# How TensorE signals completion in the per-tile transposes, Gram, layer-one and batched upper-layer helpers

A Trainium2 kernel in raw Bass, reviewed for correctness before it was run.

## The reference

~~~python
import numpy as np
import jax
import jax.numpy as jnp
def _softmax(x, axis=-1):
    return jax.nn.softmax(x, axis=axis)
def _gelu(x):
    return jax.nn.gelu(x, approximate=True)
def _silu(x):
    return jax.nn.silu(x)
def _sigmoid(x):
    return jax.nn.sigmoid(x)
def _layernorm(x, axis=-1, eps=1e-05):
    m = jnp.mean(x, axis=axis, keepdims=True)
    v = jnp.var(x, axis=axis, keepdims=True)
    return (x - m) / jnp.sqrt(v + eps)
def _scatter_add(tgt, idx, src, axis=0):
    return tgt.at[idx].add(src)
def _segment_sum(src, seg, n):
    return jax.ops.segment_sum(src, seg, n)
kernel_name = 'mk_rec_standalone_d1_rec_r8_5958ae'
def setup_inputs(seed: int=0):
    np.random.seed(seed)
    _w = jnp.asarray
    def _rec_inputs():
        import jax
        import jax.numpy as jnp
        _rk = jax.random.key(seed)
        r_dense = -0.00338568 + 1.0005 * jax.random.normal(jax.random.fold_in(_rk, 1), (2048, 13), jnp.float32)
        r_sparse_idx = jnp.stack([jax.random.randint(jax.random.fold_in(jax.random.fold_in(_rk, 2), 0), (2048,), 2, 12500, jnp.int32), jax.random.randint(jax.random.fold_in(jax.random.fold_in(_rk, 2), 1), (2048,), 1, 99999, jnp.int32), jax.random.randint(jax.random.fold_in(jax.random.fold_in(_rk, 2), 2), (2048,), 0, 12500, jnp.int32), jax.random.randint(jax.random.fold_in(jax.random.fold_in(_rk, 2), 3), (2048,), 5, 12500, jnp.int32), jax.random.randint(jax.random.fold_in(jax.random.fold_in(_rk, 2), 4), (2048,), 20, 99993, jnp.int32), jax.random.randint(jax.random.fold_in(jax.random.fold_in(_rk, 2), 5), (2048,), 0, 99993, jnp.int32), jax.random.randint(jax.random.fold_in(jax.random.fold_in(_rk, 2), 6), (2048,), 2, 99999, jnp.int32), jax.random.randint(jax.random.fold_in(jax.random.fold_in(_rk, 2), 7), (2048,), 2, 99995, jnp.int32), jax.random.randint(jax.random.fold_in(jax.random.fold_in(_rk, 2), 8), (2048,), 0, 99999, jnp.int32), jax.random.randint(jax.random.fold_in(jax.random.fold_in(_rk, 2), 9), (2048,), 2, 99986, jnp.int32), jax.random.randint(jax.random.fold_in(jax.random.fold_in(_rk, 2), 10), (2048,), 4, 99999, jnp.int32), jax.random.randint(jax.random.fold_in(jax.random.fold_in(_rk, 2), 11), (2048,), 15, 99999, jnp.int32), jax.random.randint(jax.random.fold_in(jax.random.fold_in(_rk, 2), 12), (2048,), 0, 99989, jnp.int32), jax.random.randint(jax.random.fold_in(jax.random.fold_in(_rk, 2), 13), (2048,), 5, 99990, jnp.int32), jax.random.randint(jax.random.fold_in(jax.random.fold_in(_rk, 2), 14), (2048,), 2, 99996, jnp.int32), jax.random.randint(jax.random.fold_in(jax.random.fold_in(_rk, 2), 15), (2048,), 3, 99994, jnp.int32), jax.random.randint(jax.random.fold_in(jax.random.fold_in(_rk, 2), 16), (2048,), 0, 99998, jnp.int32), jax.random.randint(jax.random.fold_in(jax.random.fold_in(_rk, 2), 17), (2048,), 13, 99998, jnp.int32), jax.random.randint(jax.random.fold_in(jax.random.fold_in(_rk, 2), 18), (2048,), 10, 12498, jnp.int32), jax.random.randint(jax.random.fold_in(jax.random.fold_in(_rk, 2), 19), (2048,), 0, 99999, jnp.int32), jax.random.randint(jax.random.fold_in(jax.random.fold_in(_rk, 2), 20), (2048,), 0, 99995, jnp.int32), jax.random.randint(jax.random.fold_in(jax.random.fold_in(_rk, 2), 21), (2048,), 1, 99998, jnp.int32), jax.random.randint(jax.random.fold_in(jax.random.fold_in(_rk, 2), 22), (2048,), 1, 99997, jnp.int32), jax.random.randint(jax.random.fold_in(jax.random.fold_in(_rk, 2), 23), (2048,), 2, 99989, jnp.int32), jax.random.randint(jax.random.fold_in(jax.random.fold_in(_rk, 2), 24), (2048,), 6, 12500, jnp.int32), jax.random.randint(jax.random.fold_in(jax.random.fold_in(_rk, 2), 25), (2048,), 2, 99995, jnp.int32)], axis=1)
        return (r_dense, r_sparse_idx)
    r_dense, r_sparse_idx = _rec_inputs()
    def _L0_rec_setup():
        import jax, jax.numpy as jnp
        import numpy as np
        B, NF, D, V, NDENSE = (2048, 26, 64, 12500, 13)
        key = jax.random.key(seed)
        ks = jax.random.split(key, 16)
        s = 0.05
        return {'dense': jax.random.normal(ks[0], (B, NDENSE), jnp.float32), 'sparse_idx': jax.random.randint(ks[1], (B, NF), 0, V), 'emb_tables': jax.random.normal(ks[2], (NF, V, D), jnp.float32) * s, 'dw1': jax.random.normal(ks[3], (NDENSE, D), jnp.float32) * s, 'db1': jnp.zeros((D,), jnp.float32), 'dw2': jax.random.normal(ks[4], (D, D), jnp.float32) * s, 'db2': jnp.zeros((D,), jnp.float32), 'ow1': jax.random.normal(ks[5], ((NF + 1) * D + NF * (NF + 1) // 2, 512), jnp.float32) * s, 'ob1': jnp.zeros((512,), jnp.float32), 'ow2': jax.random.normal(ks[6], (512, 256), jnp.float32) * s, 'ob2': jnp.zeros((256,), jnp.float32), 'ow3': jax.random.normal(ks[7], (256, 128), jnp.float32) * s, 'ob3': jnp.zeros((128,), jnp.float32), 'ow4': jax.random.normal(ks[8], (128, 1), jnp.float32) * s, 'ob4': jnp.zeros((1,), jnp.float32)}
    _L0_rec_all = _L0_rec_setup()
    _L0_rec_in = {k: v for k, v in _L0_rec_all.items() if k in ('emb_tables', 'dw1', 'db1', 'dw2', 'db2', 'ow1', 'ob1', 'ow2', 'ob2', 'ow3', 'ob3', 'ow4', 'ob4')}
    del _L0_rec_all
    return {'r_dense': r_dense, 'r_sparse_idx': r_sparse_idx, 'L0_rec_emb_tables': _L0_rec_in['emb_tables'], 'L0_rec_dw1': _L0_rec_in['dw1'], 'L0_rec_db1': _L0_rec_in['db1'], 'L0_rec_dw2': _L0_rec_in['dw2'], 'L0_rec_db2': _L0_rec_in['db2'], 'L0_rec_ow1': _L0_rec_in['ow1'], 'L0_rec_ob1': _L0_rec_in['ob1'], 'L0_rec_ow2': _L0_rec_in['ow2'], 'L0_rec_ob2': _L0_rec_in['ob2'], 'L0_rec_ow3': _L0_rec_in['ow3'], 'L0_rec_ob3': _L0_rec_in['ob3'], 'L0_rec_ow4': _L0_rec_in['ow4'], 'L0_rec_ob4': _L0_rec_in['ob4']}
def reference(r_dense, r_sparse_idx, L0_rec_emb_tables, L0_rec_dw1, L0_rec_db1, L0_rec_dw2, L0_rec_db2, L0_rec_ow1, L0_rec_ob1, L0_rec_ow2, L0_rec_ob2, L0_rec_ow3, L0_rec_ob3, L0_rec_ow4, L0_rec_ob4):
    import jax
    import jax.numpy as jnp
    def _L0_rec_ref(dense, sparse_idx, emb_tables, dw1, db1, dw2, db2, ow1, ob1, ow2, ob2, ow3, ob3, ow4, ob4):
        import jax, jax.numpy as jnp
        import numpy as np
        B, NF, D, V, NDENSE = (2048, 26, 64, 12500, 13)
        h = jax.nn.relu(dense @ dw1 + db1)
        dense_emb = jax.nn.relu(h @ dw2 + db2)
        f_ids = jnp.arange(emb_tables.shape[0])[None, :]
        sparse_emb = emb_tables[f_ids, sparse_idx]
        emb = jnp.concatenate([dense_emb[:, None, :], sparse_emb], axis=1)
        inter = jnp.einsum('bfd,bgd->bfg', emb, emb)
        iu0, iu1 = jnp.triu_indices(emb.shape[1], k=1)
        pairs = inter[:, iu0, iu1]
        z = jnp.concatenate([emb.reshape(emb.shape[0], -1), pairs], axis=1)
        z = jax.nn.relu(z @ ow1 + ob1)
        z = jax.nn.relu(z @ ow2 + ob2)
        z = jax.nn.relu(z @ ow3 + ob3)
        return z @ ow4 + ob4
    y = _L0_rec_ref(r_dense, r_sparse_idx, L0_rec_emb_tables, L0_rec_dw1, L0_rec_db1, L0_rec_dw2, L0_rec_db2, L0_rec_ow1, L0_rec_ob1, L0_rec_ow2, L0_rec_ob2, L0_rec_ow3, L0_rec_ob3, L0_rec_ow4, L0_rec_ob4)
    return y
_drawn_inputs = setup_inputs
def setup_inputs(seed=0):
    import zlib
    import numpy as np
    out = dict(_drawn_inputs(seed))
    spreads = {'L0_rec_db1': (0.0, 0.1),
     'L0_rec_db2': (0.0, 0.1),
     'L0_rec_ob1': (0.0, 0.1),
     'L0_rec_ob2': (0.0, 0.1),
     'L0_rec_ob3': (0.0, 0.1)}
    factors = {}
    for name, (base, spread) in spreads.items():
        noise = np.random.default_rng([zlib.crc32(name.encode()), seed]).standard_normal(out[name].shape)
        drawn = base * np.exp(spread * noise) if base else spread * noise
        out[name] = jnp.asarray(drawn.astype(out[name].dtype))
    for name, factor in factors.items():
        out[name] = (out[name] * factor).astype(out[name].dtype)
    return out
~~~

## The kernel before

This version passed the check below.

Parts that the change does not touch are left out, as marked.

~~~python
from contextlib import ExitStack
import numpy as np
import concourse.bass as bass
from concourse import mybir
F32 = mybir.dt.float32
I32 = mybir.dt.int32
U8 = mybir.dt.uint8
U32 = mybir.dt.uint32
ALU = mybir.AluOpType
ACT = mybir.ActivationFunctionType
P = 128
GROUPS = [(0, 4), (4, 8), (8, 12), (12, 13)]
BATCHES = [(0, 4), (4, 8), (8, 12), (12, 14), (14, 15), (15, 16)]
LAST = BATCHES[-1][0]
SP_OWN = [2, 5, 7, 9, 11, 13, 15]
HELD = 32
ACT_OWN = [6, 10, 14]
ACT_ROWS = 16
OWN = SP_OWN + ACT_OWN
LAST_GROUPS = [(0, 4), (4, 8), (8, 10), (10, 12), (12, 13)]
def kernel_body(
    nc: bass.Bass,
# ... lines 23 to 38 left out
):
    ND, B = dense_t.shape
    D = dw1.shape[1]
    H1, H2, H3 = ow1.shape[1], ow2.shape[1], ow3.shape[1]
    TILES = B // P
    NF = idx.shape[2]
    NP = NF // 2
    SLOTS = NF + 1
    NDELTA = (SLOTS - 1) // 2
    NPAIR = SLOTS * NDELTA
    QUAD = 32
    PC = 3
    PR = ow1_pairs.shape[0] // PC
    M1, M2 = H1 // P, H2 // P
    CHUNK = 512
    RING = 4
    NG = len(GROUPS)
    N = max(b - a for a, b in BATCHES) * P
    SETS = P // QUAD
    HALF = QUAD // 2
    GCOLS = SETS * SLOTS
    assert PR * PC >= NPAIR + 1 and PR <= P and 2 * D == P and H3 == P and H1 == CHUNK and GROUPS[-1][1] == NP
    assert TILES == BATCHES[-1][1] == 16
    with ExitStack() as ctx:
        def sb(name, shape, dt=F32):
            return ctx.enter_context(nc.sbuf_tensor(name, shape, dt))
        def psum(name, shape):
            return ctx.enter_context(nc.psum_tensor(name, shape, F32))
        def sem(name):
            return ctx.enter_context(nc.semaphore(name))
# ... lines 69 to 85 left out
        pairs_b = [sb(f"pairs_b{i}", [P, PC * PR]) for i in range(2)]
        pairs = [sb(f"pairs{i}", [PR, PC, P]) for i in range(2)]
        dense_sb = sb("dense_sb", [ND, B])
        dense_h = sb("dense_h", [D, B])
# ... lines 90 to 93 left out
        w1d_sb = sb("w1d_sb", [D, H1])
        w1p_sb = sb("w1p_sb", [PR, PC, H1])
        w2_sb = sb("w2_sb", [P, M1, H2])
        w3_sb = sb("w3_sb", [P, M2, H3])
        w4_sb = sb("w4_sb", [P, 1])
        bias_sb = sb("bias_sb", [P, 6])
        ident_sb = sb("ident_sb", [P, P])
        h1 = [sb(f"h1_{i}", [P, H1]) for i in range(2)]
        h1t = [sb(f"h1t{i}", [P, M1, N]) for i in range(2)]
        h2 = sb("h2", [P, M2, N])
        h3 = sb("h3", [P, N])
        y = sb("y", [1, B])
        OB2, OB3, DB1, DB2, OB4 = 0, M2, M2 + 1, M2 + 2, M2 + 3
        first_in = sem("first_in")
        idx_in = sem("idx_in")
# ... lines 109 to 129 left out
        slots_dve = sem("slots_dve")
        gram_done = sem("gram_done")
        gram_copied = sem("gram_copied")
        gram_turned = sem("gram_turned")
        gram_ext = sem("gram_ext")
        pairs_picked = sem("pairs_picked")
        pairs_turned = sem("pairs_turned")
        pairs_in = sem("pairs_in")
        l1_done = sem("l1_done")
        h1_ready = sem("h1_ready")
        h1_turned = sem("h1_turned")
        h1t_ready = sem("h1t_ready")
        l2_done = sem("l2_done")
        l3_done = sem("l3_done")
        l4_done = sem("l4_done")
        upper_out = sem("upper_out")
        last_two = sem("last_two")
        last_moved = sem("last_moved")
        last_low = sem("last_low")
        last_high = sem("last_high")
        last_pairs_in = [sem(f"last_pairs_in{c}") for c in range(PC)]
        last_ext = sem("last_ext")
        last_l1 = sem("last_l1")
        last_h1 = sem("last_h1")
        last_l2 = sem("last_l2")
        last_h2 = [sem(f"last_h2_{k}") for k in range(M2)]
        last_l3 = sem("last_l3")
        last_h3 = sem("last_h3")
# ... lines 158 to 173 left out
        def out_count(stage):
            return 4 * stage[0] + stage[1] + 1
        def upper_ps(b, s):
            if b == 3 and s < 2:
                return gram_ps[:, 2 + s, :]
            if b == 4:
                return l1_ps[0][:] if s == 1 else gram_ps[:, 3, :]
            return tr_ps[:, 1, :]
        def last_ps(s):
            return l1_ps[0][:] if s == 1 else tr_ps[:, 0 if s == 2 else 1, :]
        def two_ps(h, part):
            return ((tr_ps[:, 1, :], gram_ps[:, 3, :]), (l1_ps[0][:], tr_ps[:, 0, :]))[h][part]
        def two_move(h, part, q):
            rows_q = slice(q * QUAD, (q + 1) * QUAD)
            n = HALF // 2
            src = two_ps(h, part)[rows_q, 0:n * 2 * SLOTS].rearrange("p (j c g) -> p j c g", c=2, g=SLOTS)[:, :, q - 2, :]
            dst = gram_ps[rows_q, h, part * n * QUAD:(part + 1) * n * QUAD].rearrange(
                "p (j g) -> p j g", g=QUAD)[:, :, 0:SLOTS]
            return dst, src
        def last_turned(c):
            return (tr_ps[0:PR, 0, 0:P], tr_ps[0:PR, 1, 0:P], l1_ps[0][0:PR, 0:P])[c]
        def pair_of(t, k):
            return own[:, OWN.index(t), :] if t in OWN and k == NP - 1 else emb[:, t % RING, k, :]
        def landed(t, n):
# ... lines 198 to 211 left out
        def _(sp):
            sp.dma_start(first_sb[:], first).then_inc(first_in, 16)
            sp.dma_start(ident_sb[:], ident).then_inc(ident_in, 16)
            sp.dma_start(w1d_sb[:], ow1[0:D, :]).then_inc(w1d_in, 16)
            for n, (a, b) in enumerate(GROUPS):
                sp.dma_start(w1_sb[:, a:b, :], w1_dram[:, a:b, :]).then_inc(w1_in[n], 16)
            sp.dma_start(own_raw[:], own_idx).then_inc(own_in, 16)
            sp.dma_start(w1p_sb[:], ow1_pairs.rearrange("(c r) n -> r c n", r=PR)).then_inc(w1p_in, 16)
            sp.wait_ge(own_rows, 1)
            for first_row in range(0, P, HELD):
                fetch(sp, mybir.EngineType.SP, first_row, first_row + HELD)
            sp.dma_start(w2_sb[:], ow2.rearrange("(k p) n -> p k n", p=P)).then_inc(w234_in, 16)
            sp.dma_start(w3_sb[:], ow3.rearrange("(k p) n -> p k n", p=P)).then_inc(w234_in, 16)
            sp.dma_start(w4_sb[:], ow4).then_inc(w234_in, 16)
            for first_row in range(P, len(SP_OWN) * P, HELD):
                fetch(sp, mybir.EngineType.SP, first_row, first_row + HELD)
# ... lines 228 to 235 left out
        def _(pool):
            for t in range(TILES):
                pool.wait_ge(rows_in, min(t, 1) + 1)
                for n, (a, b) in enumerate(GROUPS):
                    if t >= 1:
                        if n == 0:
                            pool.wait_ge(transposed, t * NG - 2)
                            if t >= 2:
                                pool.wait_ge(h1_turned, t - 1)
                        elif n == 2:
                            pool.wait_ge(transposed, t * NG + 1)
                            pool.wait_ge(gram_done, 2 * t)
                        elif n == 3:
                            pool.wait_ge(transposed, t * NG + 2)
                    for c in range(2 * a, 2 * b):
                        if t >= 1 and c == 4:
                            pool.wait_ge(transposed, t * NG)
                        elif t >= 1 and c == 12:
                            pool.wait_ge(gram_done, 2 * t - 1)
                        elif t >= 1 and c == 20:
                            pool.wait_ge(pairs_turned, t)
                        if t in OWN and c == NF - 1:
                            continue
                        pool.indirect_dma_start(
                            out=pair_of(t, c // 2)[:, c % 2 * D:(c % 2 + 1) * D], out_offset=None, in_=table,
                            in_offset=bass.IndirectOffsetOnAxis(ap=rows[:, t, c:c + 1], axis=0),
                        ).then_inc(last_gathered[(c // 2 - a) // 2] if t == LAST and n == 2 else gathered[t % RING][n], 16)
        @block.vector
        def _(dve):
# ... lines 265 to 283 left out
            for i in range(2):
                nc.vector.memset(slots[i][:, :, :, SLOTS:QUAD], 0.0).then_inc(consts_in, 1)
                nc.vector.memset(pairs_b[i][:, NPAIR:NPAIR + 1], 1.0).then_inc(consts_in, 1)
                nc.vector.memset(pairs_b[i][:, NPAIR + 1:PC * PR], 0.0).then_inc(consts_in, 1)
            dve.wait_ge(own_in, 16)
            w, v_rows = own_f[:], table.shape[0] // NF
# ... lines 290 to 298 left out
            def evac_features(t, n):
                a, b = groups(t)[n]
                src = tr_ps[:, n % 2, 0:(b - a) * P].rearrange("p (k c) -> p k c", c=P)
                dve.wait_ge(transposed, t * NG + n + 1)
                nc.vector.tensor_copy(feat[t % 2][:, a:b, :], src).then_inc(feat_dve, 1)
            def group_slots(t, n):
                a, b = groups(t)[n]
                dve.wait_ge(transposed, t * NG + n + 1)
                for half, base in ((0, a), (1, NP + a)):
                    src = tr_ps[half * D:(half + 1) * D, n % 2, 0:(b - a) * P].rearrange(
                        "p (k c h j) -> p h j c k", k=b - a, h=2, j=HALF)
                    for h in range(2):
                        last = nc.vector.tensor_copy(slots[t % 2][h * D:(h + 1) * D, :, :, base:base + b - a], src[:, h])
                last.then_inc(slots_dve, 1)
            def pairs_copy(t):
                dve.wait_ge(pairs_turned, t + 1)
                nc.vector.tensor_copy(pairs[t % 2][:], tr_ps[0:PR, 0, 0:PC * P].rearrange(
                    "p (c b) -> p c b", b=P)).then_inc(pairs_in, 1)
            def hidden1_turn(t):
                dve.wait_ge(h1_turned, t + 1)
                b = sum(t >= e for _, e in BATCHES)
                c = (t - BATCHES[b][0]) * P
                nc.vector.tensor_copy(h1t[b % 2][:, :, c:c + P],
                                      l1_ps[t % 2][:].rearrange("p (m b) -> p m b", b=P)).then_inc(h1t_ready, 1)
            def gram_copies(t, half):
                dve.wait_ge(gram_done, 2 * t + half + 1)
                if half == 0 and t >= 1:
                    dve.wait_ge(gram_turned, t)
                for q in (2, 3):
                    rows_q = slice(q * QUAD, (q + 1) * QUAD)
                    src = gram_ps[rows_q, :, 0:SETS * GCOLS].rearrange(
                        "p (h k) (r c g) -> p h k r c g", h=2, r=SETS, c=SETS)[:, :, :, :, q, :]
                    dst = gram_c[rows_q].rearrange("p (h w k r) g -> p h w k r g", h=2, w=2, k=2)[:, :, half]
                    last = nc.vector.tensor_copy(dst, src)
                last.then_inc(gram_copied, 1)
            def turn_gram(t):
                dve.wait_ge(gram_copied, 4 * t + 4)
# ... lines 336 to 339 left out
            def hidden2(b):
                n = upper_cols(b)
                dve.wait_ge(l2_done, 2 * b + 2)
                nc.vector.tensor_scalar(h2[:, 1, 0:n], upper_ps(b, 1)[:, 0:n], bias_sb[:, OB2 + 1:OB2 + 2], 0.0,
                                        ALU.add, ALU.max).then_inc(upper_out, 1)
            def last_group_slots(n):
                a, b = groups(LAST)[n]
                dve.wait_ge(transposed, LAST * NG + n + 1)
                src = tr_ps[0:D, n % 2, 0:(b - a) * P].rearrange("p (k c h j) -> p h j c k", k=b - a, h=2, j=HALF)
                for h in range(2):
                    last = nc.vector.tensor_copy(slots[LAST % 2][h * D:(h + 1) * D, :, :, a:b], src[:, h])
                last.then_inc(slots_dve, 1)
            def move_twos():
                for part in range(2):
                    dve.wait_ge(last_two, 2 * part + 2)
                    for h in range(2):
                        last = nc.vector.tensor_copy(*two_move(h, part, 3))
                last.then_inc(last_moved, 1)
            def turn_last_gram():
                dve.wait_ge(gram_done, 2 * LAST + 1)
                dve.wait_ge(last_moved, 2)
                src = gram_ps[:, 0:2, :].rearrange("p k (j g) -> p g (k j)", g=QUAD)[:, 0:SLOTS, :]
                nc.vector.transpose(gram_b[LAST % 2][:, 0:SLOTS, :], src).then_inc(gram_turned, 1)
            def pick_high_pairs():
# ... lines 364 to 369 left out
                n = NDELTA + 1
                src = bass.AP(tensor=flat.tensor, offset=flat.offset + QUAD + n * (QUAD + 1),
                              ap=[flat.ap[0], [QUAD + 1, SLOTS - n], [QUAD, NDELTA]])
                nc.vector.tensor_copy(pairs_b[LAST % 2][:, n * NDELTA:NPAIR].rearrange("p (s d) -> p s d", d=NDELTA),
                                      src).then_inc(last_high, 1)
            def last_pairs_copy(c):
                dve.wait_ge(pairs_turned, LAST + 1 + c)
                nc.vector.tensor_copy(pairs[LAST % 2][:, c, :], last_turned(c)).then_inc(last_pairs_in[c], 1)
            def last_hidden2():
                dve.wait_ge(last_l2, 2)
                nc.vector.tensor_scalar(h2[:, 1, 0:P], last_ps(1)[:, 0:P], bias_sb[:, OB2 + 1:OB2 + 2], 0.0,
                                        ALU.add, ALU.max).then_inc(last_h2[1], 1)
            for t in range(LAST):
# ... lines 383 to 418 left out
        def _(act):
# ... lines 420 to 425 left out
            for c in range(B // CHUNK):
                cols = slice(c * CHUNK, (c + 1) * CHUNK)
                act.wait_ge(dense1_done, c + 1)
                nc.scalar.activation(dense_h[:, cols], gram_ps[0:D, c, :], ACT.Relu,
                                     bias=bias_sb[0:D, DB1:DB1 + 1]).then_inc(dense_h_ready, 1)
            for c in range(B // CHUNK):
                cols = slice(c * CHUNK, (c + 1) * CHUNK)
                act.wait_ge(dense2_done, c + 1)
                nc.scalar.activation(dense_e[:, cols], gram_ps[0:D, c, :], ACT.Relu,
                                     bias=bias_sb[0:D, DB2:DB2 + 1]).then_inc(dense_e_ready, 1)
            act.wait_ge(dense_e_ready, B // CHUNK)
            def evac_features(t, n):
                a, b = groups(t)[n]
                src = tr_ps[:, n % 2, 0:(b - a) * P].rearrange("p (k c) -> p k c", c=P)
                act.wait_ge(transposed, t * NG + n + 1)
                nc.scalar.copy(feat[t % 2][:, a:b, :], src).then_inc(feat_act, 1)
            def group_slots(t, n):
                a, b = groups(t)[n]
                for half, base in ((0, a), (1, NP + a)):
                    src = tr_ps[half * D:(half + 1) * D, n % 2, 0:(b - a) * P].rearrange(
                        "p (k c h j) -> p h j c k", k=b - a, h=2, j=HALF)
                    for h in range(2):
                        last = nc.scalar.copy(slots[t % 2][h * D:(h + 1) * D, :, :, base:base + b - a], src[:, h])
                last.then_inc(slots_act, 1)
            def gram_copies(t, half):
                act.wait_ge(gram_done, 2 * t + half + 1)
                if half == 0 and t >= 1:
                    act.wait_ge(gram_turned, t)
                for q in (0, 1):
                    rows_q = slice(q * QUAD, (q + 1) * QUAD)
                    src = gram_ps[rows_q, :, 0:SETS * GCOLS].rearrange(
                        "p (h k) (r c g) -> p h k r c g", h=2, r=SETS, c=SETS)[:, :, :, :, q, :]
                    dst = gram_c[rows_q].rearrange("p (h w k r) g -> p h w k r g", h=2, w=2, k=2)[:, :, half]
                    last = nc.scalar.copy(dst, src)
                last.then_inc(gram_copied, 1)
            def pick_pairs(t):
                act.wait_ge(gram_turned, t + 1)
# ... lines 463 to 466 left out
                flat = g[:].rearrange("p g f -> p (g f)")
                src = bass.AP(tensor=flat.tensor, offset=flat.offset + QUAD,
                              ap=[flat.ap[0], [QUAD + 1, SLOTS], [QUAD, NDELTA]])
                nc.scalar.copy(pairs_b[t % 2][:, 0:NPAIR].rearrange("p (s d) -> p s d", d=NDELTA), src).then_inc(
                    pairs_picked, 1)
            def hidden1(t):
                act.wait_ge(l1_done, t + 1)
                nc.scalar.activation(h1[t % 2][:], l1_ps[t % 2][:], ACT.Relu).then_inc(h1_ready, 1)
            def hidden2(b):
                n = upper_cols(b)
                act.wait_ge(l2_done, 2 * b + 1)
                nc.scalar.activation(h2[:, 0, 0:n], upper_ps(b, 0)[:, 0:n], ACT.Relu,
                                     bias=bias_sb[:, OB2:OB2 + 1]).then_inc(upper_out, 1)
            def hidden3(b):
                n = upper_cols(b)
                act.wait_ge(l3_done, b + 1)
                nc.scalar.activation(h3[:, 0:n], upper_ps(b, 2)[:, 0:n], ACT.Relu,
                                     bias=bias_sb[:, OB3:OB3 + 1]).then_inc(upper_out, 1)
            def result(b):
                n, c = upper_cols(b), BATCHES[b][0] * P
                act.wait_ge(l4_done, b + 1)
                nc.scalar.activation(y[0:1, c:c + n], upper_ps(b, 3)[0:1, 0:n], ACT.Identity,
                                     bias=bias_sb[0:1, OB4:OB4 + 1]).then_inc(upper_out, 1)
            def dense_slots(t):
                src = dense_e[:, t * P:(t + 1) * P].rearrange("p (c h j) -> p h j c", h=2, j=HALF)
                for h in range(2):
                    last = nc.scalar.copy(slots[t % 2][h * D:(h + 1) * D, :, :, NF], src[:, h])
                last.then_inc(dense_slot, 1)
            def upper_act(b, s):
                if s == 0:
# ... lines 497 to 501 left out
            def last_group_slots(n):
                a, b = groups(LAST)[n]
                act.wait_ge(transposed, LAST * NG + n + 1)
                src = tr_ps[D:2 * D, n % 2, 0:(b - a) * P].rearrange("p (k c h j) -> p h j c k", k=b - a, h=2, j=HALF)
                for h in range(2):
                    last = nc.scalar.copy(slots[LAST % 2][h * D:(h + 1) * D, :, :, NP + a:NP + b], src[:, h])
                last.then_inc(slots_act, 1)
            def move_twos():
                for part in range(2):
                    act.wait_ge(last_two, 2 * part + 2)
                    for h in range(2):
                        last = nc.scalar.copy(*two_move(h, part, 2))
                last.then_inc(last_moved, 1)
            def pick_low_pairs():
                act.wait_ge(gram_turned, LAST + 1)
                flat = gram_b[LAST % 2][:].rearrange("p g f -> p (g f)")
                n = NDELTA + 1
                src = bass.AP(tensor=flat.tensor, offset=flat.offset + QUAD,
                              ap=[flat.ap[0], [QUAD + 1, n], [QUAD, NDELTA]])
                nc.scalar.copy(pairs_b[LAST % 2][:, 0:n * NDELTA].rearrange("p (s d) -> p s d", d=NDELTA),
                               src).then_inc(last_low, 1)
            def last_pairs_copy(c):
                act.wait_ge(pairs_turned, LAST + 1 + c)
                nc.scalar.copy(pairs[LAST % 2][:, c, :], last_turned(c)).then_inc(last_pairs_in[c], 1)
            def last_hidden1(part):
                m = slice(2 * part, 2 * part + 2)
                act.wait_ge(last_l1, part + 1)
                src = (l1_ps[LAST % 2][:, 0:2 * P], gram_ps[:, 2, 0:2 * P])[part].rearrange("p (m b) -> p m b", b=P)
                nc.scalar.activation(h1t[1][:, m, 0:P], src, ACT.Relu).then_inc(last_h1, 1)
            def last_hidden2():
                act.wait_ge(last_l2, 1)
                nc.scalar.activation(h2[:, 0, 0:P], last_ps(0)[:, 0:P], ACT.Relu,
                                     bias=bias_sb[:, OB2:OB2 + 1]).then_inc(last_h2[0], 1)
            def fetch_some(i):
# ... lines 536 to 540 left out
            def last_hidden3():
                act.wait_ge(last_l3, 1)
                nc.scalar.activation(h3[:, 0:P], last_ps(2)[:, 0:P], ACT.Relu,
                                     bias=bias_sb[:, OB3:OB3 + 1]).then_inc(last_h3, 1)
            def last_result():
# ... lines 546 to 571 left out
            group_slots(15, 0)
            pick_pairs(14)
            hidden1(14)
            dense_slots(15)
            hidden2(4)
            evac_features(15, 2)
            group_slots(15, 2)
            hidden3(4)
            result(4)
            last_group_slots(4)
            move_twos()
            pick_low_pairs()
            last_pairs_copy(1)
            last_hidden1(0)
            last_hidden1(1)
            last_hidden2()
            last_hidden3()
            last_result()
        @block.tensor
        def _(pe):
            pe.wait_ge(dense_w_in, 4 * 16)
            for c in range(B // CHUNK):
                nc.tensor.matmul(gram_ps[0:D, c, :], dw1_sb[:], dense_sb[:, c * CHUNK:(c + 1) * CHUNK],
                                 start=True, stop=True).then_inc(dense1_done, 1)
            for c in range(B // CHUNK):
                pe.wait_ge(dense_h_ready, c + 1)
                nc.tensor.matmul(gram_ps[0:D, c, :], dw2_sb[:], dense_h[:, c * CHUNK:(c + 1) * CHUNK],
                                 start=True, stop=True).then_inc(dense2_done, 1)
            pe.wait_ge(ident_in, 16)
            pe.wait_ge(consts_in, 6)
            pe.wait_ge(dense_e_ready, B // CHUNK)
            def transposes(t, n):
                a, b = GROUPS[n]
                if n >= 2:
                    pe.wait_ge((slots_act, slots_dve)[n % 2], 2 * t + 1)
                if n == 1 and t >= 1 and end_stage(t - 1):
                    pe.wait_ge(upper_out, out_count(end_stage(t - 1)))
                if n == 2 and t >= 1:
                    pe.wait_ge(pairs_in, t)
                if n == 3 and mid_stages(t):
                    pe.wait_ge(upper_out, out_count(mid_stages(t)[0]))
                pe.wait_ge(gathered[t % RING][n], landed(t, n))
                if t in OWN and n == NG - 1:
                    pe.wait_ge(fetched[OWN.index(t)], 16 * P)
                for k in range(a, b):
                    last = nc.tensor.transpose(tr_ps[:, n % 2, (k - a) * P:(k - a + 1) * P], pair_of(t, k),
                                               ident_sb[:])
                last.then_inc(transposed, 1)
            def last_transposes(n):
                a, b = LAST_GROUPS[n]
                if n in (2, 3):
                    pe.wait_ge(last_gathered[n - 2], 32 * (b - a))
                else:
                    pe.wait_ge(gathered[LAST % RING][3], landed(LAST, NG - 1))
                    if LAST in OWN:
                        pe.wait_ge(fetched[OWN.index(LAST)], 16 * P)
                for k in range(a, b):
                    last = nc.tensor.transpose(tr_ps[:, n % 2, (k - a) * P:(k - a + 1) * P], pair_of(LAST, k),
                                               ident_sb[:])
                last.then_inc(transposed, 1)
            def turn_pairs(t, evacuated):
                pe.wait_ge(slots_act, evacuated)
                pe.wait_ge(pairs_picked, t + 1)
                for c in range(PC):
                    mm = nc.tensor.transpose(tr_ps[0:PR, 0, c * P:(c + 1) * P],
                                             pairs_b[t % 2][:, c * PR:(c + 1) * PR], ident_sb[:])
                mm.then_inc(pairs_turned, 1)
            def gram(t, half):
                if half == 0:
                    pe.wait_ge(dense_slot, t + 1)
                    pe.wait_ge(slots_act, 2 * t + 2)
                    pe.wait_ge(slots_dve, 2 * t + 2)
                    if t == 14:
                        pe.wait_ge(upper_out, out_count((3, 1)))
                if 2 * t + half > 0:
                    pe.wait_ge(gram_copied, 4 * t + 2 * half)
                for j in range(half * HALF // 2, (half + 1) * HALF // 2):
                    for h in range(2):
                        x = slots[t % 2][h * D:(h + 1) * D, j]
                        bank, r = 2 * h + j // SETS % 2, j % SETS
                        mm = nc.tensor.matmul(gram_ps[:, bank, r * GCOLS:(r + 1) * GCOLS],
                                              x.rearrange("p c f -> p (c f)"), x[:, :, 0:SLOTS],
                                              start=True, stop=True)
                mm.then_inc(gram_done, 1)
            def features1(t, a, b):
                for n in range(a, b):
                    if n == 0:
                        if t == 0:
                            pe.wait_ge(w1d_in, 16)
                        if t >= 2:
                            pe.wait_ge(h1t_ready, t - 1)
                        nc.tensor.matmul(l1_ps[t % 2][:], dense_e[:, t * P:(t + 1) * P], w1d_sb[:],
                                         start=True, stop=False)
                    else:
                        if n in (1, 9):
                            pe.wait_ge(feat_act, 2 * t + 1 + n // 9)
                        if n in (5, 13):
                            pe.wait_ge(feat_dve, 2 * t + 1 + n // 13)
                        if t == 0 and n % 4 == 1:
                            pe.wait_ge(w1_in[n // 4], 16)
                        nc.tensor.matmul(l1_ps[t % 2][:], feat[t % 2][:, n - 1, :], w1_sb[:, n - 1, :],
                                         start=False, stop=False)
            def pairs1(t):
                if t == 0:
                    pe.wait_ge(w1p_in, 16)
                pe.wait_ge(pairs_in, t + 1)
                for c in range(PC):
                    mm = nc.tensor.matmul(l1_ps[t % 2][:], pairs[t % 2][:, c, :], w1p_sb[:, c, :],
                                          start=False, stop=c == PC - 1)
                mm.then_inc(l1_done, 1)
            def turn_hidden1(t):
                pe.wait_ge(h1_ready, t + 1)
                for m in range(M1):
                    mm = nc.tensor.transpose(l1_ps[t % 2][:, m * P:(m + 1) * P], h1[t % 2][:, m * P:(m + 1) * P],
                                             ident_sb[:])
                mm.then_inc(h1_turned, 1)
            def upper(b, s, evacuated):
                n = upper_cols(b)
                pe.wait_ge(slots_dve, evacuated)
                if b + s > 0 and (b, s) not in ((3, 1), (4, 1)):
                    pe.wait_ge(upper_out, 4 * b + s)
                if (b, s) == (3, 0):
                    pe.wait_ge(gram_copied, 4 * 13 + 4)
                if s == 0:
                    pe.wait_ge(h1t_ready, BATCHES[b][1])
                    if b == 0:
                        pe.wait_ge(w234_in, 48)
                if s in (0, 1):
                    for k in range(M1):
                        mm = nc.tensor.matmul(upper_ps(b, s)[:, 0:n], w2_sb[:, k, s * P:(s + 1) * P], h1t[b % 2][:, k, 0:n],
                                              start=(k == 0), stop=(k == M1 - 1))
                    mm.then_inc(l2_done, 1)
                elif s == 2:
                    for k in range(M2):
                        mm = nc.tensor.matmul(upper_ps(b, s)[:, 0:n], w3_sb[:, k, :], h2[:, k, 0:n],
                                              start=(k == 0), stop=(k == M2 - 1))
                    mm.then_inc(l3_done, 1)
                else:
                    nc.tensor.matmul(upper_ps(b, s)[0:1, 0:n], w4_sb[:], h3[:, 0:n], start=True, stop=True).then_inc(l4_done, 1)
            def last_gram():
                pe.wait_ge(slots_act, 2 * LAST + 3)
                pe.wait_ge(slots_dve, 2 * LAST + 3)
                n = HALF // 2
                for part in range(2):
                    if part == 0:
                        pe.wait_ge(feat_dve, 2 * LAST + 2)
                    else:
                        pe.wait_ge(feat_dve, 2 * LAST + 3)
                        pe.wait_ge(upper_out, out_count((4, 3)))
                    for j in range(n):
                        for h in range(2):
                            x = slots[LAST % 2][h * D:(h + 1) * D, part * n + j, 2:4]
                            mm = nc.tensor.matmul(two_ps(h, part)[2 * QUAD:P, j * 2 * SLOTS:(j + 1) * 2 * SLOTS],
                                                  x.rearrange("p c f -> p (c f)"), x[:, :, 0:SLOTS],
                                                  start=True, stop=True)
                            if j == n - 1:
                                mm.then_inc(last_two, 1)
                for j in range(HALF):
                    for c in range(2):
                        for h in range(2):
                            x = slots[LAST % 2][h * D:(h + 1) * D, j, c]
                            mm = nc.tensor.matmul(gram_ps[c * QUAD:(c + 1) * QUAD, h, j * QUAD:j * QUAD + SLOTS],
                                                  x, x[:, 0:SLOTS], start=True, stop=True)
                mm.then_inc(gram_done, 1)
            def turn_last_pairs():
                pe.wait_ge(feat_dve, 2 * LAST + 3)
                pe.wait_ge(last_low, 1)
                for c in range(PC):
                    if c == 1:
                        pe.wait_ge(last_high, 1)
                    nc.tensor.transpose(last_turned(c), pairs_b[LAST % 2][:, c * PR:(c + 1) * PR],
                                        ident_sb[:]).then_inc(pairs_turned, 1)
            def last_l1_ps(m):
                return (l1_ps[LAST % 2][:], gram_ps[:, 2, :])[m // 2][:, m % 2 * P:(m % 2 + 1) * P]
            def last_features1(a, b, parts=range(M1)):
                for n in range(a, b):
                    if n == 0:
                        pe.wait_ge(h1t_ready, LAST - 1)
                        pe.wait_ge(gram_copied, 4 * LAST)
                        w, x = w1d_sb[:], dense_e[:, LAST * P:B]
                    else:
                        if n in (1, 9):
                            pe.wait_ge(feat_act, 2 * LAST + 1 + n // 9)
                        if n in (5, 11, 13):
                            pe.wait_ge(feat_dve, 2 * LAST + 1 + n // 11 + n // 13)
                        w, x = w1_sb[:, n - 1, :], feat[LAST % 2][:, n - 1, :]
                    for m in parts:
                        nc.tensor.matmul(last_l1_ps(m), w[:, m * P:(m + 1) * P], x,
                                         start=(n == 0 and m % 2 == 0), stop=False)
            def last_pairs1():
                for c in range(PC):
                    pe.wait_ge(last_pairs_in[c], 1)
                    for m in range(M1):
                        mm = nc.tensor.matmul(last_l1_ps(m), w1p_sb[:, c, m * P:(m + 1) * P],
                                              pairs[LAST % 2][:, c, :], start=False, stop=c == PC - 1 and m % 2 == 1)
                        if c == PC - 1 and m % 2 == 1:
                            mm.then_inc(last_l1, 1)
            def last_layer2():
                for part in range(2):
                    pe.wait_ge(last_h1, part + 1)
                    for s in range(M2):
                        for k in (2 * part, 2 * part + 1):
                            mm = nc.tensor.matmul(last_ps(s)[:, 0:P], w2_sb[:, k, s * P:(s + 1) * P],
                                                  h1t[1][:, k, 0:P], start=(k == 0), stop=(k == M1 - 1))
                        if part == 1:
                            mm.then_inc(last_l2, 1)
            def last_layer3():
                for k in range(M2):
                    pe.wait_ge(last_h2[k], 1)
                    mm = nc.tensor.matmul(last_ps(2)[:, 0:P], w3_sb[:, k, :], h2[:, k, 0:P],
                                          start=(k == 0), stop=(k == M2 - 1))
                mm.then_inc(last_l3, 1)
            def last_layer4():
                pe.wait_ge(last_h3, 1)
                nc.tensor.matmul(last_ps(3)[0:1, 0:P], w4_sb[:], h3[:, 0:P], start=True, stop=True).then_inc(last_l4, 1)
            for t in range(LAST):
                transposes(t, 0)
# ... lines 789 to 849 left out
def kernel(**inputs):
# ... lines 851 to 855 left out
    NF, V, D = x["emb_tables"].shape
    B = x["r_dense"].shape[0]
    NP, SLOTS = NF // 2, NF + 1
# ... lines 859 to 871 left out
    base = _np.tile(_np.arange(NF, dtype=_np.int32) * (V + P - 1), (P, 1))
# ... lines 873 to 889 left out
    arrays = {k: _np.ascontiguousarray(v) for k, v in arrays.items()}
    nc = _bacc.Bacc("TRN2", target_bir_lowering=False, num_devices=1)
    args = [nc.dram_tensor(k, a.shape, _mybir.dt.from_np(a.dtype), kind="ExternalInput").ap()
            for k, a in arrays.items()]
    args.append(nc.dram_tensor("out_dram", (B, 1), F32, kind="ExternalOutput").ap())
# ... lines 895 to 898 left out
~~~

## The change

The steady-state TensorE helpers used to attach each completion increment to the last matmul or transpose of a burst. Now each burst issues its instructions plainly and ends with a standalone drain that carries the increment, so the semaphore rises only when the engine has finished the whole burst. Semaphore names, amounts and positions stay as they were, and every consumer keeps its wait. The helpers for the last tile keep their per-instruction increments, because these hand over partial results.

~~~diff
--- before.py
+++ after.py
@@ -613,11 +613,10 @@
                 pe.wait_ge(gathered[t % RING][n], landed(t, n))
                 if t in OWN and n == NG - 1:
                     pe.wait_ge(fetched[OWN.index(t)], 16 * P)
                 for k in range(a, b):
-                    last = nc.tensor.transpose(tr_ps[:, n % 2, (k - a) * P:(k - a + 1) * P], pair_of(t, k),
-                                               ident_sb[:])
-                last.then_inc(transposed, 1)
+                    nc.tensor.transpose(tr_ps[:, n % 2, (k - a) * P:(k - a + 1) * P], pair_of(t, k), ident_sb[:])
+                nc.tensor.drain().then_inc(transposed, 1)
             def last_transposes(n):
                 a, b = LAST_GROUPS[n]
                 if n in (2, 3):
                     pe.wait_ge(last_gathered[n - 2], 32 * (b - a))
@@ -632,11 +631,11 @@
             def turn_pairs(t, evacuated):
                 pe.wait_ge(slots_act, evacuated)
                 pe.wait_ge(pairs_picked, t + 1)
                 for c in range(PC):
-                    mm = nc.tensor.transpose(tr_ps[0:PR, 0, c * P:(c + 1) * P],
-                                             pairs_b[t % 2][:, c * PR:(c + 1) * PR], ident_sb[:])
-                mm.then_inc(pairs_turned, 1)
+                    nc.tensor.transpose(tr_ps[0:PR, 0, c * P:(c + 1) * P],
+                                        pairs_b[t % 2][:, c * PR:(c + 1) * PR], ident_sb[:])
+                nc.tensor.drain().then_inc(pairs_turned, 1)
             def gram(t, half):
                 if half == 0:
                     pe.wait_ge(dense_slot, t + 1)
                     pe.wait_ge(slots_act, 2 * t + 2)
@@ -648,12 +647,12 @@
                 for j in range(half * HALF // 2, (half + 1) * HALF // 2):
                     for h in range(2):
                         x = slots[t % 2][h * D:(h + 1) * D, j]
                         bank, r = 2 * h + j // SETS % 2, j % SETS
-                        mm = nc.tensor.matmul(gram_ps[:, bank, r * GCOLS:(r + 1) * GCOLS],
+                        nc.tensor.matmul(gram_ps[:, bank, r * GCOLS:(r + 1) * GCOLS],
                                               x.rearrange("p c f -> p (c f)"), x[:, :, 0:SLOTS],
                                               start=True, stop=True)
-                mm.then_inc(gram_done, 1)
+                nc.tensor.drain().then_inc(gram_done, 1)
             def features1(t, a, b):
                 for n in range(a, b):
                     if n == 0:
                         if t == 0:
@@ -675,17 +674,17 @@
                 if t == 0:
                     pe.wait_ge(w1p_in, 16)
                 pe.wait_ge(pairs_in, t + 1)
                 for c in range(PC):
-                    mm = nc.tensor.matmul(l1_ps[t % 2][:], pairs[t % 2][:, c, :], w1p_sb[:, c, :],
-                                          start=False, stop=c == PC - 1)
-                mm.then_inc(l1_done, 1)
+                    nc.tensor.matmul(l1_ps[t % 2][:], pairs[t % 2][:, c, :], w1p_sb[:, c, :],
+                                     start=False, stop=c == PC - 1)
+                nc.tensor.drain().then_inc(l1_done, 1)
             def turn_hidden1(t):
                 pe.wait_ge(h1_ready, t + 1)
                 for m in range(M1):
-                    mm = nc.tensor.transpose(l1_ps[t % 2][:, m * P:(m + 1) * P], h1[t % 2][:, m * P:(m + 1) * P],
-                                             ident_sb[:])
-                mm.then_inc(h1_turned, 1)
+                    nc.tensor.transpose(l1_ps[t % 2][:, m * P:(m + 1) * P], h1[t % 2][:, m * P:(m + 1) * P],
+                                        ident_sb[:])
+                nc.tensor.drain().then_inc(h1_turned, 1)
             def upper(b, s, evacuated):
                 n = upper_cols(b)
                 pe.wait_ge(slots_dve, evacuated)
                 if b + s > 0 and (b, s) not in ((3, 1), (4, 1)):
@@ -697,18 +696,19 @@
                     if b == 0:
                         pe.wait_ge(w234_in, 48)
                 if s in (0, 1):
                     for k in range(M1):
-                        mm = nc.tensor.matmul(upper_ps(b, s)[:, 0:n], w2_sb[:, k, s * P:(s + 1) * P], h1t[b % 2][:, k, 0:n],
-                                              start=(k == 0), stop=(k == M1 - 1))
-                    mm.then_inc(l2_done, 1)
+                        nc.tensor.matmul(upper_ps(b, s)[:, 0:n], w2_sb[:, k, s * P:(s + 1) * P], h1t[b % 2][:, k, 0:n],
+                                         start=(k == 0), stop=(k == M1 - 1))
+                    nc.tensor.drain().then_inc(l2_done, 1)
                 elif s == 2:
                     for k in range(M2):
-                        mm = nc.tensor.matmul(upper_ps(b, s)[:, 0:n], w3_sb[:, k, :], h2[:, k, 0:n],
-                                              start=(k == 0), stop=(k == M2 - 1))
-                    mm.then_inc(l3_done, 1)
+                        nc.tensor.matmul(upper_ps(b, s)[:, 0:n], w3_sb[:, k, :], h2[:, k, 0:n],
+                                         start=(k == 0), stop=(k == M2 - 1))
+                    nc.tensor.drain().then_inc(l3_done, 1)
                 else:
-                    nc.tensor.matmul(upper_ps(b, s)[0:1, 0:n], w4_sb[:], h3[:, 0:n], start=True, stop=True).then_inc(l4_done, 1)
+                    nc.tensor.matmul(upper_ps(b, s)[0:1, 0:n], w4_sb[:], h3[:, 0:n], start=True, stop=True)
+                    nc.tensor.drain().then_inc(l4_done, 1)
             def last_gram():
                 pe.wait_ge(slots_act, 2 * LAST + 3)
                 pe.wait_ge(slots_dve, 2 * LAST + 3)
                 n = HALF // 2
~~~

## The check

The check is the build for the chip, then a run in the instruction-level simulator with its race detector on. The run must end, and the outputs must be finite and agree with the reference within bounds. The ways it can end:

A. it passes
B. a data race: two accesses to the same memory (SBUF, PSUM or DRAM) that nothing orders, a PSUM bank conflict among them
C. a semaphore race: a wait that different increments can meet, or an increment or clear that is not ordered with a wait and can change what the wait sees
D. deadlock or hang: instructions wait on each other for ever, whether the build finds the cycle, the simulator stops, or the run times out
E. NaN or inf turns up in an output or on the way
F. wrong values: finite, but they differ from the reference by more than the check allows
G. a read of memory that was never written or still holds another tile's data, or an access out of bounds
H. the build refuses the kernel: no space, an operand or instruction that the hardware rules do not allow, or a check of the builder such as low-precision accumulation
I. the chip stops the program with an error

## The review, before the run

**What moves.** Nine increments in seven helpers move from the last PE instruction to `nc.tensor.drain().then_inc(...)`. The semaphores are `transposed`, `pairs_turned`, `gram_done`, `l1_done`, `h1_turned`, `l2_done`, `l3_done` and `l4_done`, with `l2_done` serving two stages. No operand, address, start/stop flag or wait changes.

**Does the drain stand for completion?** This is the central question. A trailing nop would only show that earlier work had been dispatched, and consumers would then read PSUM under a live write. The Trainium skill, in "PSUM — Partial Sum Buffer", separates the two cases: an increment on a nop is no completion signal, while a drain waits until the engine is idle. The code uses `drain()` everywhere. Each increment therefore comes no earlier than the old one and covers every matmul of the burst.

**PSUM readers.**
- `tr_ps`: `evac_features` and `group_slots` wait `transposed >= t * NG + n + 1`, and the drain follows the last transpose of that group.
- `gram_ps`: `gram_copies` waits `2 * t + half + 1`. The drain sits outside both the `j` and `h` loops, so there is one increment per half.
- `l1_ps`: `hidden1` waits `l1_done >= t + 1`. The drain follows all three pair chunks and so also the earlier `features1` matmuls. `hidden1_turn` waits `h1_turned >= t + 1`.
- `upper_ps`: stages 0 and 1 each add one to `l2_done`, matching `2 * b + 1` and `2 * b + 2`. Stages 2 and 3 each add one per batch.

**SBUF reuse.** The pool's gathers into the `emb` ring wait on `transposed`, `gram_done`, `pairs_turned` and `h1_turned`. PE reads of `emb`, `slots`, `pairs_b` and `h1` finish before the drain does, so these guards are at least as strong as before.

**Counts.**
- `transposed`: 15 tiles times 4 gives 60. Tile 15 has five groups, which gives 65, and the last waits are `LAST * NG + n + 1`, at most 65.
- `gram_done`: 30 from `gram`, then one from `last_gram`, meeting `2 * LAST + 1` = 31.
- `pairs_turned`: 15 from `turn_pairs`, then three from `turn_last_pairs`, meeting 16, 17 and 18.
- `l1_done` and `h1_turned`: 15 each, and `hidden1(14)` waits for 15.
- `l2_done` ends at 10 for five batches; `l3_done` and `l4_done` end at 5.

**Least trusted place.** `transposed`, `gram_done` and `pairs_turned` are now raised by drains for most of the run and by PE instructions at the end. If a late transpose could increment before an earlier drain, a wait could be met by the wrong event. Both come from one PE stream. The drain is issued first and holds until the engine is idle, and later transposes follow it. For example, `pairs_turned` reaches 15 by drains before `turn_last_pairs` issues its first transpose.

**Deadlock.** A drain waits only for earlier PE instructions, whose own waits were satisfied before they issued. It needs nothing from ACT, DVE or the pool that the old stream did not already need at that point. No wait was inserted between a burst and its drain. Delaying the increment by the pipeline tail cannot close a cycle.

**Accumulation groups.** `features1` leaves `l1_ps[t % 2]` open while other helpers run, and drains now fall inside that open group. A drain writes no PSUM and does not touch the has-written bits. `start=False` on later matmuls still adds.

**Banks.** `upper_ps` for batches 3 and 4 uses `gram_ps` and `l1_ps` banks under existing waits such as `out_count((3, 1))`. PE issue order into those banks is unchanged, and PE still writes only after the same waits.

**Python and build.** The names `mm` and `last` are dropped only where no later line of the same helper uses them. `last_transposes`, `last_gram`, `last_pairs1` and `last_layer2` still bind their own. The `upper` branches each keep their drain at branch level. No operand rule is involved, and numerics are identical.

The remaining doubt is whether the race detector credits a PE drain with all earlier matmuls.

A 91%, B 4%, C 2%, D 1%, E 0%, F 0.5%, G 0.5%, H 1%, I 0%

Forecast: A

## The result

The version passed the check. It also gave the right result on a Trainium2 chip.

## Which parts matter

Each of these was run through the same check:

- the change without its part at lines 617 to 619 (from `last = nc.tensor.transpose(tr_ps[:, n % 2, (k - a) * P:(k - a + 1) * P`) of the kernel before: passed the check
- the change without its part at lines 679 to 681 (from `mm = nc.tensor.matmul(l1_ps[t % 2][:], pairs[t % 2][:, c, :], w1p_sb[:`) of the kernel before: passed the check
- the change without its part at lines 701 to 710 (from `mm = nc.tensor.matmul(upper_ps(b, s)[:, 0:n], w2_sb[:, k, s * P:(s + 1`) of the kernel before: passed the check

## Why

**What changed in substance.** Eight increments in six helpers (`transposes`, `turn_pairs`, `gram`, `pairs1`, `turn_hidden1`, `upper`) move from a PE instruction to a drain directly after it. Every wait, amount, operand and start/stop flag is as before. The only question is whether the new event is late enough, and raised the right number of times.

**Late enough.** The Trainium skill, in "PSUM — Partial Sum Buffer", says that an increment on a trailing nop shows dispatch only, while a drain waits for the engine to go fully idle. `nc.tensor.drain().then_inc(gram_done, 1)` therefore rises after every matmul of its half. `gram_copies` reads the banks only behind `wait_ge(gram_done, 2 * t + half + 1)` on ACT and on DVE. The race detector accepted this.

With a nop in place of the drain, the copies could start under a live write (not run).

**Right number of times.** Each drain stands outside its instruction loop.
- `transposed`: one increment per group, read as `t * NG + n + 1`. A drain indented into `for k in range(a, b)` would add four for group 0, so group 3's wait of 4 would be met after group 0 (not run).
- `gram_done`: 15 tiles times two halves give 30, and `last_gram` makes 31, the value `2 * LAST + 1` that `turn_last_gram` waits for.
- `pairs_turned`: 15 from drains, then three from `turn_last_pairs`, meeting 16, 17 and 18.
- `l2_done`: one drain serves stages 0 and 1, so five batches give 10, which is `2 * b + 2` at `b = 4`.

**Mixed sources on one semaphore.** `transposed`, `gram_done` and `pairs_turned` also get increments attached to instructions in the last-tile helpers. All come from the one PE stream, and the drains stand in front of the last-tile bursts in it. The run passed with this mixture.

**Buffers used again.** On the lines printed, `emb` is read by PE only through `pair_of` in the transposes. Before tile 4 reuses ring slot 0, the pool waits `transposed >= t * NG - 2`, which is 14, while tile 0's four groups were done at 4. A later increment makes this guard stricter, never weaker.

**No new cycle.** A drain waits only for PE work already issued in front of it, and no wait was put between a burst and its drain. PE's next wait stands after the increment in the code, as before. A drain placed after the following helper's wait could have made PE wait for a consumer that was itself waiting for the drain (not run).

**Open accumulation.** `features1` leaves `l1_ps[t % 2]` open with `stop=False`. A drain writes no output, so the later `start=False` matmuls still add; the values agreed with the reference.

**What the runs with a part left out show.** Putting the old form back in `transposes`, in `pairs1`, or in all four stages of `upper` passed each time. For this check, drain and attached increment are thus interchangeable in these three helpers, each taken alone. The other parts were not left out separately.

**Not settled.** None of the runs gives a time, so what the drains cost in PE overlap is unknown. The order of the PE calls in the main loop is partly left out, so reuse that rests on that order cannot be traced in full from the lines printed.

## On a chip

A simulator pass leaves open whether a PE drain on the chip really holds its increment until the last PSUM write has landed. The skill page "PSUM — Partial Sum Buffer" says that it waits for an idle engine, and the recorded chip run gave the right result, but neither shows the cost in time.

## The review in hindsight

The forecast was right. The deciding step was to separate the drain from a nop: "a drain waits until the engine is idle. The code uses `drain()` everywhere. Each increment therefore comes no earlier than the old one and covers every matmul of the burst." The counts for `transposed`, `gram_done` and `pairs_turned`, together with the one PE stream, then closed the mixed-source doubt, and the doubt left about the race detector was answered by the pass.

One statement is wrong. "Nine increments in seven helpers" is a miscount: the diff has eight `drain()` lines in six helpers, since the two stages of `l2_done` share one line. The slip does not touch the conclusion.

## What to carry to other kernels

When an increment moves from an instruction to a separate one behind it, first ask which kind it is: the PSUM page treats a drain as a completion signal and a nop as none. Then check that it sits outside the burst's loop if the old increment did, that it is raised once for each old increment, and that no wait stands between the burst and it. Where other helpers still raise the same semaphore from instructions, count both sources together up to the highest wait.
